# A change to a kernel

A Trainium2 kernel in raw Bass. Each change is traced through the code before it is run; then its result is given, and at the end why.

## The inputs

From the reference program:

~~~python
kernel_name = 'mk_gnn_resnorm_d1_gnn_r32_d9e19a'
~~~

The reference program's inputs, by name, type and shape:

~~~text
x: float32 [3125, 128]
src: int32 [50000]
dst: int32 [50000]
L0_gnn_q1_w: float32 [128, 256]
L0_gnn_q1_b: float32 [256]
L0_gnn_k1_w: float32 [128, 256]
L0_gnn_k1_b: float32 [256]
L0_gnn_v1_w: float32 [128, 256]
L0_gnn_v1_b: float32 [256]
L0_gnn_s1_w: float32 [128, 128]
L0_gnn_s1_b: float32 [128]
L0_gnn_q2_w: float32 [128, 256]
L0_gnn_q2_b: float32 [256]
L0_gnn_k2_w: float32 [128, 256]
L0_gnn_k2_b: float32 [256]
L0_gnn_v2_w: float32 [128, 256]
L0_gnn_v2_b: float32 [256]
L0_gnn_s2_w: float32 [128, 128]
L0_gnn_s2_b: float32 [128]
L0_gnn_lin1_w: float32 [128, 128]
L0_gnn_lin1_b: float32 [128]
L0_gnn_lin2_w: float32 [128, 128]
L0_gnn_lin2_b: float32 [128]
~~~

## The kernel

This version passes the check below. Parts that the changes do not touch are left out, as marked.

~~~python
import concourse.bass as bass
import numpy as np
from concourse import mybir
from concourse.alu_op_type import AluOpType as ALU
from contextlib import ExitStack
P = 128
NODES, EDGES, F, HEADS = 3125, 50000, 128, 2
CHUNKS = -(-EDGES // P)
BINS = -(-NODES // P)
SLOTS = BINS * P
PAD_NODE = SLOTS - 1
FULL = EDGES // P
TAIL = EDGES - FULL * P
CT = -(-CHUNKS // P)
SIZES = (26, 36, 44) + 4 * (48,) + (44, 40, 34)
STARTS = tuple(int(n) for n in np.cumsum((0,) + SIZES))
NBLK, BLK, STEPS = len(SIZES), max(SIZES), STARTS[-1]
RING = 98
UN = 4
RB, LOAD_AHEAD = 8, 4
BC = 8
GQ = 8
S_SLOTS = 9
DVE_EVERY = 6
TAIL_SLOTS = 24
NB = 3
G = 4
BR = G * HEADS + 2
BP = 32
BK = 2 * BP + BR
ENDS = 97
LATE_TILE, MASK_TILE = 10, 12
PE_AHEAD = 1
SKIP_SLOT, SKIP_EVERY = 5, 3
T_AHEAD = 2
LATE_ENDS, LATE_ROWS, LATE_DST, LATE_MASKS = 1, 1, 6, 7
LATE_BIAS_2, LATE_SKIP = 3, 5
LATE_BIAS = (2, 4, 6)
EARLY_CHUNKS = 8
NGR = -(-BINS // G)
C1 = F + 1
CW = HEADS * C1
ROW_SETS = -(-NBLK // G)
BANDS = tuple((P * t, min(P * t + P + BINS, STEPS)) for t in range(CT))
CUTS = sorted({n for band in BANDS for n in band})
REGIONS = tuple((a, b, tuple(t for t, (lo, hi) in enumerate(BANDS) if lo <= a and b <= hi)) for a, b in zip(CUTS, CUTS[1:]))
BIG = 1e30
EPS_LN = 1e-5
FAR = -1e4
BLOCK_OF = tuple(j for j in range(NBLK) for _ in range(SIZES[j]))
assert CHUNKS + BINS - 1 <= STEPS and STEPS % BC == 0 and STEPS % RB == 0
SPAN = BINS - 1
assert RING > SPAN + max(SIZES) + S_SLOTS + 1 and CHUNKS < 4 * RING
assert LATE_ROWS + 2 * (ROW_SETS - 1) < LATE_DST and LATE_MASKS + T_AHEAD + 2 <= MASK_TILE
assert LATE_MASKS + 2 + BINS <= SIZES[0] + S_SLOTS
def group(g):
    k = min(G, BINS - g * G)
    return g * G, k, k * P
def program(nc, A, out):
    f32, i32, bf16 = mybir.dt.float32, mybir.dt.int32, mybir.dt.bfloat16
    ACT = mybir.ActivationFunctionType
    AX = mybir.AxisListType.X
    x_d, src_d, dst_d = A["x"], A["src"], A["dst"]
    h_d = nc.dram_tensor("h_rows", (SLOTS, F), f32, kind="Internal").ap()
    dl_d = nc.dram_tensor("local_dst_rows", (STEPS, P), bf16, kind="Internal").ap()
    ctx = ExitStack()
    with ctx:
        def sb(name, shape, dt=f32):
            return ctx.enter_context(nc.sbuf_tensor(name, shape, dt))
        def sem(name):
            return ctx.enter_context(nc.semaphore(name))
        x_rows = sb("x_rows", [P, BINS, F])
        xT = sb("xT", [P, SLOTS])
        gathered = sb("gathered", [P, RING, C1])
        table = sb("table", [P, BINS, 3, CW], bf16)
        acc = sb("acc", [P, BINS, CW])
        def lender(whole):
            used = [0]
            def lend(shape, dt=f32):
                n = int(np.prod(shape))
                w = n // 2 if dt == bf16 else n
                v = whole[:, used[0]:used[0] + w]
                used[0] += w
                v = v if dt == f32 else v.bitcast(dt)
                if len(shape) == 2:
                    v = v.rearrange("p (a b) -> p a b", a=shape[0])
                if len(shape) == 3:
                    v = v.rearrange("p (a b c) -> p a b c", a=shape[0], b=shape[1])
                return v
            return lend
        tmp = lender(acc[:, :, :].rearrange("p t c -> p (t c)"))
# ... lines 92 to 95 left out
        before = tmp([CT, STEPS])
# ... lines 97 to 100 left out
        table_f = table[:, :, :, :].rearrange("p t a c -> p t (a c)").bitcast(f32)
        tmp = lender(table_f[:, 0:MASK_TILE, :].rearrange("p t c -> p (t c)"))
# ... lines 103 to 109 left out
        tmp = lender(table_f[:, LATE_TILE:MASK_TILE, :].rearrange("p t c -> p (t c)"))
        wlin = tmp([2, F])
        qk_bias = tmp([2, CW])
        tmp = lender(table_f[:, MASK_TILE:BINS, :].rearrange("p t c -> p (t c)"))
        dl_r = tmp([NBLK, P])[0:BLK]
        dl_rb = tmp([NBLK, P], bf16)[0:BLK]
        same = tmp([NBLK, P], bf16)[0:BLK]
        firsts = tmp([STEPS])[0:2]
        lasts = tmp([STEPS])[0:2]
        single = tmp([STEPS])[0:2]
        joined = tmp([STEPS])[0:2]
        bias_rows = tmp([G * F])[0:BP + BR]
        bias_top = tmp([G * F], bf16)[0:BP + BR]
        tmp = lender(table_f[:, 0:MASK_TILE, :].rearrange("p t c -> p (t c)"))
        skip = tmp([BINS, F])
        tmp = lender(table_f[:, MASK_TILE:BINS, :].rearrange("p t c -> p (t c)"))
        h_out = [tmp([G, F]) for _ in range(2)]
        tmp = lender(gathered[:, :, :].rearrange("p s c -> p (s c)"))
        u_n = [tmp([G * HEADS, F]) for _ in range(2)]
        uT = [tmp([HEADS, G * P]) for _ in range(2)]
        den = tmp([NGR, G * HEADS])
        rden = tmp([NGR, G * HEADS])
        stats = tmp([BINS, 6])
        mv = tmp([BINS, 2])
# ... lines 134 to 166 left out
        wskip = sb("wskip", [P, 2, F])
# ... lines 168 to 198 left out
        left = sb("left", [P, 2, CW])
        ps = ctx.enter_context(nc.psum_tensor("ps", [P, 8, 512], f32))
        bank_t = [ps[:, i, :] for i in (0, 1, 2)]
        bank_u = [ps[:, i, :] for i in (3, 4, 5)]
        bank_s, bank_r = ps[:, 6, :], ps[:, 7, :]
        bank_x = [ps[:, 0, :], ps[:, 1, :]]
        bank_h1 = ps[:, 2, :]
        bank_p = [ps[:, 3, :], ps[:, 4, :]]
        bank_b = ps[:, 5, :]
        bank_w = ps[:, 7, :]
        SEMS = """src_pad pads_set frame_set consts_set src_in edges_in src_ready src_tp src_e_ready x_in wqk_in weights_in dve_step ident_ready key_ready key_mm sel_ready columns_ready ends_mm ends_read rows_set frames_set prep_mm
        prep_copied rb_ready first_mm masks_ready ones_set bias_top_ready bias_rest weights_tp weights_tp_copied wk_bias
        bq_ready qk_mm qk_ready bias_ready wskip_ready hot_t_ready t_ready alpha_ready apart_act apart_dve whot_ready
        u_ready u_added row_tp row_ready ends_ready m_end_ready m_end_tp link_m_ready link_tp drop_ready
        shrink_ready shrink_d_ready factor_mm off_ready off_tp below_ready scan_step acc_clear
        x_tp xT_ready un_ready node_step uT_tp uT0_ready uT1_ready projected rows_read h_tp hT_ready
        skip_mm skip_read
        t_mm part1 left_ready part2 part3 var_ready std_ready shift_ready y_ready y_out""".split()
        S = {n: sem(n) for n in SEMS}
# ... lines 218 to 224 left out
        N_EDGE_DMA = 3
        N_QK_DMA = 2 * (2 + 2)
        N_WEIGHT_DMA = 2 * (3 + G + 2)
        PREP = 2 + ROW_SETS
        NAMES = [("q1", "q2"), ("k1", "k2"), ("v1", "v2"), ("s1", "s2"), ("lin1", "lin2")]
        AHEAD = {"ACT": 2, "DVE": 3}
        SCAN_LINKS = 9
        def chain(eng, s, base=0):
            n = [0]
            def link_(ins):
                n[0] += 1
                ins.then_inc(s, 1)
                eng.wait_ge(s, base + n[0])
            link_.n = n
            return link_
        def rev(t):
            return t[:, ::-1]
        def bins_of(etype, step):
            _, v = nc.values_load_multi_w_load_instructions(
                bin_i[0:1, step:step + RB], engines=[etype], min_val=0, max_val=BINS - 1,
                skip_runtime_bounds_check_because="a step's bin is step - chunk, within 0..24 by the staircase")
            return v
        def tiles_of(etype, step):
            _, v = nc.values_load_multi_w_load_instructions(
                tile_i[0:1, step:step + RB, :].rearrange("o s v -> o (s v)"), engines=[etype], min_val=0, max_val=CHUNKS,
                skip_runtime_bounds_check_because="a step's tile of nodes, within 0..24 by the staircase, and the number of "
                                                  "chunks up to its own, 1..CHUNKS")
            return [(v[2 * k].with_bounds(min_val=0, max_val=BINS - 1), (v[2 * k + 1] & 511).with_bounds(min_val=1, max_val=CHUNKS)) for k in range(RB)]
        def slots_of(etype, step):
            _, v = nc.values_load_multi_w_load_instructions(
                slot_i[0:1, step:step + RB], engines=[etype], min_val=0, max_val=RING - 1,
                skip_runtime_bounds_check_because="a chunk's slot is its number modulo RING")
            return v
        def slots():
            t = c = 0
            while c < STEPS:
                j = next((j for j in range(NBLK) if 0 <= t - STARTS[j + 1] < S_SLOTS), None)
                k = max((j for j in range(NBLK) if STARTS[j + 1] + S_SLOTS <= t), default=None)
                n = 0
                if k is not None:
                    since, width = t - STARTS[k + 1] - S_SLOTS + 1, (SIZES + (TAIL_SLOTS,))[k + 1]
                    n = min(STARTS[k] + SIZES[k] * since // width, STARTS[k + 1]) - c
                yield (t if t < STEPS else None), ((j, t - STARTS[j + 1]) if j is not None else None), range(c, c + n)
                t, c = t + 1, c + n
        def skip_group(t, late):
            g, rest = divmod(t - STEPS - SKIP_SLOT - late, SKIP_EVERY)
            return g if rest == 0 and 0 <= g < NGR else None
        by_dve = [False] * STEPS
        for a, _, cs in slots():
            for c in cs:
                by_dve[c] = a is None or c % DVE_EVERY == 1
        def made(l, c, dve):
            return l * by_dve.count(dve) + by_dve[:c + 1].count(dve)
        dl_flat = dl_d.rearrange("(o s) e -> o (s e)", o=1)
        per_layer = STEPS // BC
        def spread_rows(eng, n):
            q = n % per_layer
            eng.dma_start(dl_bc[:, n % 2, :], dl_flat[:, q * BC * P:(q + 1) * BC * P].to_broadcast([P, BC * P])
                          ).then_inc(dl_in[n % 2], 16)
        @block.sync
        def _(sp):
# ... lines 286 to 301 left out
                def bias(n):
                    return A[f"L0_gnn_{NAMES[n][l]}_b"]
# ... lines 304 to 310 left out
            def store_rows(w):
                sp.wait_ge(S["rb_ready"], w + 1)
                for j in range(G * w, min(G * (w + 1), NBLK)):
                    sp.dma_start(dl_d[STARTS[j]:STARTS[j + 1], :], dl_rb[0:SIZES[j], j, :]).then_inc(rows_out[w], 16)
            store_rows(0)
            sp.wait_ge(rows_out[0], 16 * G)
# ... lines 317 to 332 left out
            for g in range(NGR):
                t0, k, _ = group(g)
                sp.wait_ge(S["y_ready"], g + 1)
                if t0 + k < BINS:
                    sp.dma_start(out[t0 * P:(t0 + k) * P, :].rearrange("(t p) f -> p t f", p=P),
                                 x_rows[:, t0:t0 + k, :]).then_inc(S["y_out"], 16)
                else:
                    assert k == 1
                    sp.dma_start(out[t0 * P:NODES, :], x_rows[0:NODES - t0 * P, t0, :]).then_inc(S["y_out"], 16)
            sp.wait_ge(S["y_out"], 16 * NGR)
        @block.gpsimd
        def _(pool):
            def iota(t, step, n, base_step):
                return nc.gpsimd.iota(t, [[step, n]], base=0, channel_multiplier=base_step,
                                      allow_small_or_imprecise_dtypes=True)
# ... lines 348 to 350 left out
            nc.gpsimd.memset(dst_i[:, CT - 1, :], PAD_NODE).then_inc(S["pads_set"], 1)
            nc.gpsimd.memset(x_rows[:, BINS - 1, :], 0.0).then_inc(S["pads_set"], 1)
            nc.gpsimd.memset(bias_rows, 0.0).then_inc(S["pads_set"], 1)
            nc.gpsimd.memset(ends[:, :, :], 0.0)
# ... lines 355 to 361 left out
            for l, rows in enumerate((x_d, h_d)):
                if l == 1:
                    for k in range(2):
                        pool.wait_ge(h_saved[k], 16 * len(range(k, NGR, 2)))
                    nc.gpsimd.memset(gathered[:, :, F:C1], 1.0).then_inc(S["ones_set"], 1)
                for c in range(CHUNKS):
# ... lines 368 to 379 left out
        def _(act):
# ... lines 381 to 397 left out
            def row_set(w):
                act.wait_ge(S["prep_copied"], w + 2)
                nc.scalar.copy(dl_rb[:, G * w:min(G * (w + 1), NBLK), :],
                               dl_r[:, G * w:min(G * (w + 1), NBLK), :]).then_inc(S["rb_ready"], 1)
# ... lines 402 to 408 left out
            for g in range(NGR):
                t0, k, w = group(g)
                act.wait_ge(S["x_tp"], g + 1)
                nc.scalar.copy(xT[:, t0 * P:t0 * P + w], bank_x[g % 2][:, 0:w]).then_inc(S["xT_ready"], 1)
            def split(l, k):
                n = l * BINS + k
                if k < BINS:
                    if l == 0 and k == MASK_TILE:
                        act.wait_ge(S["masks_ready"], 1)
                        for w in range(ROW_SETS):
                            act.wait_ge(rows_out[w], 16 * len(range(G * w, min(G * (w + 1), NBLK))))
                    if l == 1 and k == MASK_TILE:
                        for i in range(2):
                            act.wait_ge(h_saved[i], 16 * len(range(i, NGR, 2)))
                    if l == 0 and k == LATE_TILE:
                        act.wait_ge(S["bias_ready"], 2)
                        act.wait_ge(S["wskip_ready"], 1)
                    act.wait_ge(S["t_mm"], n + 1)
                    nc.scalar.copy(table[:, k, 0, :], bank_u[n % NB][:, 0:CW]).then_inc(S["part1"], 1)
                if k >= 1:
                    act.wait_ge(S["left_ready"], n)
                    nc.scalar.copy(table[:, k - 1, 1, :], left[:, (n - 1) % 2, :]).then_inc(S["part2"], 1)
            def scan(l, j, piece):
                s, r = l * NBLK + j, SIZES[j]
                if piece == 0:
                    act.wait_ge(S["row_tp"], s + 1)
                    nc.scalar.copy(a_row[0:r, :, :].rearrange("p h e -> p (h e)"),
                                   bank_s[0:r, 0:2 * P]).then_inc(S["row_ready"], 1)
                if piece == 4:
                    act.wait_ge(S["drop_ready"], s + 1)
                    nc.scalar.activation(shrink[:, :], drop[:, 1:2], ACT.Exp,
                                         scale=-1.0).then_inc(S["shrink_ready"], 1)
                if piece == 8:
                    act.wait_ge(S["off_tp"], s + 1)
                    nc.scalar.copy(below[:, j % 2, :, 0:r], bank_s[:, 256:256 + 2 * r].rearrange("p (h e) -> p h e", h=HEADS)
                                   ).then_inc(S["below_ready"], 1)
            def split_bias(part):
                if part == 0:
                    act.wait_ge(S["weights_in"], 16 * N_WEIGHT_DMA)
                    act.wait_ge(S["frames_set"], 1)
                else:
                    act.wait_ge(S["bias_rest"], part)
                for l in range(2):
                    last = nc.scalar.copy(bias_b[BP * part:BP * part + BR, l, :], bias_rows[BP * l:BP * l + BR, :])
                if part < 2:
                    last = nc.scalar.copy(bias_top, bias_rows)
                last.then_inc(S["bias_top_ready"], 1)
            def spread_ahead(l, a):
                n = l * per_layer + a // BC + 2
                if n < 2 * per_layer:
                    act.wait_ge(S["hot_t_ready"], n - 1)
                    if l == 0 and n < per_layer:
                        w = BLOCK_OF[(n + 1) * BC - 1] // G
                        if w != BLOCK_OF[n * BC - 1] // G:
                            act.wait_ge(rows_out[w], 16 * len(range(G * w, min(G * (w + 1), NBLK))))
                    spread_rows(act, n)
            def far_apart(l, c):
                if l * STEPS + c >= UN:
                    act.wait_ge(S["whot_ready"], l * STEPS + c - UN + 1)
                nc.scalar.activation(apart[:, c % UN, :], col_b[:, :], ACT.Square,
                                     bias=ndl_e[:, c:c + 1]).then_inc(S["apart_act"], 1)
            def weigh(l, c):
                n, j = l * STEPS + c, BLOCK_OF[c]
                if c == STARTS[j]:
                    act.wait_ge(S["below_ready"], l * NBLK + j + 1)
                if by_dve[c]:
                    act.wait_ge(S["apart_dve"], made(l, c, True))
                else:
                    act.wait_ge(S["apart_act"], made(l, c, False))
# ... lines 478 to 484 left out
            for l in range(2):
                for k in range(T_AHEAD + 1):
                    split(l, k)
                for t, (a, s, cs) in enumerate(slots()):
# ... lines 489 to 494 left out
                    if a is not None and a + T_AHEAD + 1 <= BINS:
                        split(l, a + T_AHEAD + 1)
                    if a is not None and a % BC == 0:
                        spread_ahead(l, a)
                    k = None if a is None else a - LATE_MASKS - 2
                    if k is not None and 0 <= k < BINS:
                        if l == 0 and k == 0:
                            act.wait_ge(S["masks_ready"], 1)
                        nc.scalar.copy(acc[:, k, :], zeros[:, :]).then_inc(S["acc_clear"], 1)
                    if s is not None:
                        scan(l, *s)
                    for c in cs:
                        for k in range(c + AHEAD["ACT"] if c else 0, min(c + AHEAD["ACT"] + 1, STEPS)):
                            if not by_dve[k]:
                                far_apart(l, k)
                        weigh(l, c)
                for g in range(NGR + 3):
                    if g < NGR:
                        t0, k, w = group(g)
# ... lines 514 to 517 left out
                        nc.scalar.copy(ratio[:, g % 2, :], bank_w[0:BK, g % 2 * P:(g % 2 + 1) * P])
                        nc.scalar.copy(uT[g % 2][:, 0, 0:w], bank_x[g % 2][:, 0:w]).then_inc(S["uT0_ready"], 1)
                        if l == 1:
                            nc.scalar.copy(uT[g % 2][:, 1, 0:w], bank_h1[:, 0:w]).then_inc(S["uT1_ready"], 1)
                    if l == 0 and 2 <= g < NGR + 2:
                        q = g - 2
                        t0, k, w = group(q)
                        act.wait_ge(S["h_tp"], q + 1)
                        nc.scalar.copy(xT[:, t0 * P:t0 * P + w], bank_b[:, 0:w]).then_inc(S["hT_ready"], 1)
                    if l == 1 and 2 <= g < NGR + 2:
                        t0, k, _ = group(g - 2)
# ... lines 529 to 538 left out
        def _(pe):
            PE = mybir.EngineType.PE
            pe.wait_ge(S["ident_ready"], 1)
            pe.wait_ge(S["src_ready"], 1)
            nc.tensor.transpose(bank_t[0][:, 0:P], src_f[:, 0, :], ident[:, :]).then_inc(S["src_tp"], 1)
            def prepare(r):
                b = banks[max(r - 1, 0) % 2]
# ... lines 546 to 562 left out
                last.then_inc(S["prep_mm"], 1)
            def by_steps(o, rows):
                for p0, p1, ts in REGIONS:
                    for t in ts:
                        last = nc.tensor.matmul(o[:, p0:p1], rows[:, t, :], sel[:, t, p0:p1],
                                                start=(t == ts[0]), stop=(t == ts[-1]))
                return last
            def x_tiles(g):
                t0, k, w = group(g)
                if g >= 2:
                    pe.wait_ge(S["xT_ready"], g - 1)
                for t in range(k):
                    last = nc.tensor.transpose(bank_x[g % 2][:, t * P:(t + 1) * P], x_rows[:, t0 + t, :], ident[:, :])
                last.then_inc(S["x_tp"], 1)
            prepare(0)
            pe.wait_ge(S["key_ready"], 1)
            nc.tensor.matmul(bank_u[2][:, 0:CT], below_one, key[:, :], start=True, stop=False)
            nc.tensor.matmul(bank_u[2][:, 1:CT], corner, key[:, 0:CT - 1], start=False, stop=True).then_inc(S["key_mm"], 1)
            pe.wait_ge(S["src_e_ready"], 1)
            pe.wait_ge(S["wqk_in"], 16 * N_QK_DMA)
# ... lines 583 to 590 left out
            for m in range(4):
# ... lines 592 to 600 left out
                nc.tensor.matmul(bank_u[m % 2][:, 256:256 + C1], bq_wide[:, m, :], wkT[:, m, :],
                                 start=True, stop=True).then_inc(S["qk_mm"], 1)
            pe.wait_ge(S["columns_ready"], 1)
            by_steps(bank_r[0:ENDS], ends).then_inc(S["ends_mm"], 1)
# ... lines 605 to 607 left out
            def late_prepare(a):
                for w in range(1, ROW_SETS):
                    if a == LATE_ROWS + 2 * (w - 1):
                        prepare(1 + w)
                if a == LATE_DST - 1:
                    prepare(PREP - 1)
                if a == LATE_MASKS:
                    pe.wait_ge(S["prep_copied"], PREP)
                    nc.tensor.matmul(bank_r[:, 0:STEPS], ones[0:1, :], firsts[0:1], start=True, stop=True
                                     ).then_inc(S["first_mm"], 1)
            def make_t(l, k):
# ... lines 619 to 624 left out
                if k == 0 and l == 1:
                    pe.wait_ge(S["bias_ready"], 2)
                    pe.wait_ge(S["rows_read"], NGR)
                    pe.wait_ge(S["hT_ready"], NGR)
                if n >= NB:
                    pe.wait_ge(S["left_ready"], n - NB + 1)
                nc.tensor.matmul(bank_u[n % NB][:, 0:CW], xT[:, k * P:(k + 1) * P], qk[:, l, :], start=True, stop=False)
                nc.tensor.matmul(bank_u[n % NB][:, 0:CW], ones_b[:, :], bias3[:, l, :],
                                 start=False, stop=True).then_inc(S["t_mm"], 1)
            def make_skip(l, g):
                t0, k, _ = group(g)
                pe.wait_ge(S["alpha_ready"], (l + 1) * STEPS)
                if l == 0 and g == 0:
                    pe.wait_ge(S["wskip_ready"], 1)
                    pe.wait_ge(S["weights_in"], 16 * N_WEIGHT_DMA)
                if g >= 2:
                    pe.wait_ge(S["skip_read"], l * NGR + g - 1)
                for t in range(k):
                    last = nc.tensor.matmul(bank_x[g % 2][:, t * P:(t + 1) * P], xT[:, (t0 + t) * P:(t0 + t + 1) * P],
                                            wskip[:, l, :], start=True, stop=True)
                last.then_inc(S["skip_mm"], 1)
            def step_t(l, t, b, count):
                n = l * STEPS + t
                if t % BC == 0:
                    pe.wait_ge(S["hot_t_ready"], n // BC + 1)
                if n >= NB:
                    pe.wait_ge(S["alpha_ready"], n - NB + 1)
                pe.wait_ge(landed[l], count)
                for part in range(3):
                    last = nc.tensor.matmul(bank_t[n % NB][:, 0:CW], hot_t[:, n // BC % 2, t % BC, :],
                                            table[:, bass.ds(b, 1), part, :].rearrange("p o c -> p (o c)"),
                                            start=(part == 0), stop=(part == 2))
                last.then_inc(S["t_ready"], 1)
            def step_u(l, c, slot):
                n = l * STEPS + c
                if n >= NB:
                    pe.wait_ge(S["u_added"], n - NB + 1)
                pe.wait_ge(S["whot_ready"], n + 1)
                for h in range(HEADS):
                    last = nc.tensor.matmul(bank_u[n % NB][:, h * C1:(h + 1) * C1], whot[:, c % UN, h, :],
                                            gathered[:, bass.ds(slot, 1), :].rearrange("p o c -> p (o c)"),
                                            start=True, stop=True)
                last.then_inc(S["u_ready"], 1)
            def scan(l, j, piece):
                s, r = l * NBLK + j, SIZES[j]
                if piece == 0:
                    pe.wait_ge(S["alpha_ready"], l * STEPS + STARTS[j + 1])
                    for h in range(HEADS):
                        last = nc.tensor.transpose(bank_s[0:r, h * P:(h + 1) * P], alpha[:, j % 2, h, 0:r], ident[:, :])
                    last.then_inc(S["row_tp"], 1)
                if piece == 2:
                    pe.wait_ge(S["m_end_ready"], s + 1)
                    for n in range(2):
                        last = nc.tensor.transpose(bank_r[0:2, n * 64:n * 64 + r], m_end[0:r, 2 * n:2 * n + 2],
                                                   ident[0:r, 0:r])
                    last.then_inc(S["m_end_tp"], 1)
                if piece == 4:
                    pe.wait_ge(S["link_m_ready"], s + 1)
                    for n in range(2):
                        last = nc.tensor.transpose(bank_r[0:r, 256 + 2 * n:258 + 2 * n], link_m[:, n, 0:r],
                                                   ident[0:2, 0:2])
                    last.then_inc(S["link_tp"], 1)
                if piece == 6:
                    pe.wait_ge(S["shrink_d_ready"], s + 1)
                    nc.tensor.matmul(bank_r[:, 300:302], ones[:, :], shrink_d[:, :],
                                     start=True, stop=True).then_inc(S["factor_mm"], 1)
                if piece == 7:
                    pe.wait_ge(S["off_ready"], s + 1)
                    for h in range(HEADS):
                        last = nc.tensor.transpose(bank_s[:, 256 + h * r:256 + (h + 1) * r], a_off[0:r, h, :],
                                                   ident[0:r, 0:r])
                    last.then_inc(S["off_tp"], 1)
            for l in range(2):
# ... lines 698 to 700 left out
                for t, (a, s, cs) in enumerate(slots()):
# ... lines 702 to 718 left out
                        scan(l, *s)
                    for c in cs:
                        if c == 0:
                            slot = slots_of(PE, 0)
                        elif c % RB == 0:
                            slot = slot_next
                        if c % RB == RB - LOAD_AHEAD and c + LOAD_AHEAD < STEPS:
                            slot_next = slots_of(PE, c + LOAD_AHEAD)
                        step_u(l, c, slot[c % RB])
                    if skip_group(t, 0) is not None:
                        make_skip(l, skip_group(t, 0))
                for g in range(NGR + 2):
                    if g < NGR:
                        t0, k, w = group(g)
                        m = l * NGR + g
                        if g == 0:
                            pe.wait_ge(S["skip_read"], (l + 1) * NGR)
                        pe.wait_ge(S["un_ready"], m + 1)
                        if g >= 1:
                            pe.wait_ge(S["uT0_ready"], m)
                            pe.wait_ge(S["uT1_ready"], m)
                        nc.tensor.transpose(bank_w[0:3 * BP, g % 2 * P:(g % 2 + 1) * P],
                                            has[:, g % 2, :, :].rearrange("p s r -> p (s r)"), ident[:, :])
                        for h in range(HEADS):
                            for t in range(k):
                                last = nc.tensor.transpose((bank_x[g % 2], bank_h1)[h][:, t * P:(t + 1) * P],
# ... lines 745 to 773 left out
        def _(dve):
            DVE = mybir.EngineType.DVE
            V = nc.vector
# ... lines 777 to 787 left out
            def copied(r, ins):
                ins.then_inc(S["prep_copied"], 1)
# ... lines 790 to 794 left out
            V.scalar_tensor_tensor(out=key[:, :], in0=lastbin_i[:, :], scalar=1.0, in1=chunk_f[:, :],
                                   op0=ALU.add, op1=ALU.add).then_inc(S["key_ready"], 1)
            dve.wait_ge(S["key_ready"], 1)
            for t in range(CT):
# ... lines 799 to 815 left out
            V.scalar_tensor_tensor(out=ends[:, :, 96], in0=ring_f[:, 1, :], scalar=-float(RING), in1=ring_f[:, 0, :],
                                   op0=ALU.mult, op1=ALU.add).then_inc(S["columns_ready"], 1)
            V.memset(dl_r, 0.0)
            step(V.memset(ones_b[:, :], 0.0))
            for k in (0, 32, 64):
                V.memset(ones_b[k:k + 1, :], 1.0)
            def row_set(w):
                dve.wait_ge(S["prep_mm"], w + 2)
                for j in range(G * w, min(G * (w + 1), NBLK)):
                    last = V.tensor_scalar(dl_r[0:SIZES[j], j, :],
                                           banks[w % 2][0:SIZES[j], (j % G) * P:(j % G + 1) * P],
                                           part128[0:SIZES[j], 0:1], float(STARTS[j] * P), ALU.subtract, ALU.subtract)
                copied(2 + w, last)
# ... lines 829 to 832 left out
            def bias_parts(l):
                wide, row = slice(0, 65), lambda k: slice(k, k + 1)
                step(V.tensor_copy(bias3[wide, l, :], qk_bias[wide, l, :]))
                step(V.tensor_tensor(qk_bias[wide, l, :], qk_bias[wide, l, :], bias3[wide, l, :], ALU.subtract))
                V.tensor_copy(bias3[row(32), l, :], qk_bias[row(32), l, :])
                step(V.tensor_copy(bias3[row(64), l, :], qk_bias[row(64), l, :]))
                step(V.tensor_tensor(qk_bias[row(64), l, :], qk_bias[row(64), l, :], bias3[row(64), l, :], ALU.subtract))
                V.tensor_copy(bias3[row(64), l, :], qk_bias[row(64), l, :]).then_inc(S["bias_ready"], 1)
# ... lines 841 to 847 left out
            def read_ends():
                V.tensor_tensor(firsts, bank_r[0:2, 0:STEPS], step128[0:2], ALU.subtract)
                V.tensor_tensor(lasts, bank_r[32:34, 0:STEPS], step128[0:2], ALU.subtract).then_inc(S["ends_read"], 1)
                step(V.tensor_copy(bin_i[:, :], tile_i[:, :, 0]))
                V.memset(run_b[:, :], -BIG)
                V.memset(link[:, :], 0.0)
                V.memset(seg_f[:, :, 0:1], 0.0)
                V.memset(seg_b[:, :, 0:1], 0.0)
                V.memset(bias_b[:, :, :], 0.0)
                step(V.memset(has[:, :, :, :], 0.0))
                V.memset(has[:, :, :, BR - 2:BR], 1.0).then_inc(S["frames_set"], 1)
            def split(l, k):
                n = l * BINS + k
                if k < BINS:
                    dve.wait_ge(S["part1"], n + 1)
                    if n >= 2:
                        dve.wait_ge(S["part3"], n - 1)
                    V.tensor_tensor(left[:, n % 2, :], bank_u[n % NB][:, 0:CW], table[:, k, 0, :],
                                    ALU.subtract).then_inc(S["left_ready"], 1)
                if k >= 1:
                    dve.wait_ge(S["part2"], n)
                    V.tensor_tensor(table[:, k - 1, 2, :], left[:, (n - 1) % 2, :], table[:, k - 1, 1, :],
                                    ALU.subtract).then_inc(S["part3"], 1)
            def penalty(o, i):
                return V.tensor_scalar(o, i, 1.0, BIG, ALU.subtract, ALU.mult)
# ... lines 873 to 887 left out
            def first_hots():
                dve.wait_ge(S["first_mm"], 1)
                for j in range(NBLK):
                    last = V.tensor_scalar(first_hot[:, j:j + 1], bank_r[:, STARTS[j]:STARTS[j] + 1], part_f[:, 0:1], None,
                                           ALU.is_equal)
                last.then_inc(S["masks_ready"], 1)
            def late_prepare(a):
# ... lines 895 to 899 left out
                if a == LATE_SKIP:
                    dve.wait_ge(S["weights_in"], 16 * N_WEIGHT_DMA)
                    V.tensor_tensor(wskip[:, :, :], wskip[:, :, :], wlin[:, :, :], ALU.add).then_inc(S["wskip_ready"], 1)
                for w in range(1, ROW_SETS):
                    if a == LATE_ROWS + 2 * w - 1:
# ... lines 905 to 918 left out
            def one_hot_t(q):
                dve.wait_ge(dl_in[q % 2], 16 * (q // 2 + 1))
                V.tensor_scalar(hot_t[:, q % 2, :, :].rearrange("p k e -> p (k e)"), dl_bc[:, q % 2, :],
                                part_f[:, 0:1], None, ALU.is_equal).then_inc(S["hot_t_ready"], 1)
            def step_alpha(l, t, slot):
                n, j = l * STEPS + t, BLOCK_OF[t]
                if n >= 2:
                    dve.wait_ge(S["alpha_ready"], n - 1)
                dve.wait_ge(S["t_ready"], n + 1)
                for h in range(HEADS):
                    last = V.scalar_tensor_tensor(
                        out=junk[:, t % 2, h, :], in0=bank_t[n % NB][:, h * C1:(h + 1) * C1], scalar=1.0,
                        in1=gathered[:, bass.ds(slot, 1), :].rearrange("p o c -> p (o c)"), op0=ALU.mult, op1=ALU.mult,
                        accum_out=alpha[:, j % 2, h, t - STARTS[j]:t - STARTS[j] + 1])
                last.then_inc(S["alpha_ready"], 1)
            def far_apart(l, c):
                n = l * STEPS + c
                if n >= UN:
                    dve.wait_ge(S["whot_ready"], n - UN + 1)
                V.tensor_scalar(apart[:, c % UN, :], ncol_b[:, :], ndl_e[:, c:c + 1], None,
                                ALU.not_equal).then_inc(S["apart_dve"], 1)
            def read_skip(l, g):
                t0, k, w = group(g)
                dve.wait_ge(S["skip_mm"], l * NGR + g + 1)
                product = bank_x[g % 2][:, 0:w].rearrange("p (t f) -> p t f", t=k)
                if l == 0:
                    V.tensor_copy(skip[:, t0:t0 + k, :], product).then_inc(S["skip_read"], 1)
                else:
                    rows = x_rows[:, t0:t0 + k, :]
                    V.tensor_tensor(rows, rows, product, ALU.add).then_inc(S["skip_read"], 1)
            def step_add(l, c, b):
                n = l * STEPS + c
                if n >= 1:
                    dve.wait_ge(S["u_added"], n)
                dve.wait_ge(S["u_ready"], n + 1)
                bin_acc = acc[:, bass.ds(b, 1), :].rearrange("p o c -> p (o c)")
                V.tensor_tensor(bin_acc, bank_u[n % NB][:, 0:CW], bin_acc, ALU.add).then_inc(S["u_added"], 1)
            def scan(l, j, piece):
                s = l * NBLK + j
                ln = chain(dve, S["scan_step"], s * SCAN_LINKS + {1: 0, 3: 1, 5: 4, 6: 6, 7: 7}.get(piece, 0))
                p0, r = STARTS[j], SIZES[j]
                if piece == 1:
                    dve.wait_ge(S["row_ready"], s + 1)
                    for n, mask in enumerate((in_last, in_first)):
                        last = V.tensor_tensor(a_end[0:r, 2 * n:2 * n + 2, :], a_row[0:r, :, :],
                                               mask[0:r, j:j + 1, :].to_broadcast([r, HEADS, P]), ALU.add)
                    ln(last)
                    V.tensor_reduce(m_end[0:r, :], a_end[0:r, :, :], AX, ALU.max).then_inc(S["m_end_ready"], 1)
                if piece == 3:
                    dve.wait_ge(S["m_end_tp"], s + 1)
                    V.tensor_tensor_scan(run_f[:, 1:r + 1], carry_f[:, p0:p0 + r], bank_r[0:2, 0:r],
                                         run_f[:, 0:1], ALU.add, ALU.max)
                    ln(V.tensor_tensor_scan(rev(run_b[:, BLK - r:BLK]), carry_b[:, STEPS - p0 - r:STEPS - p0],
                                            rev(bank_r[0:2, 64:64 + r]),
                                            -BIG, ALU.add, ALU.max))
                    V.tensor_tensor(link_m[:, 0, 0:r], run_f[:, 0:r], linkneg[:, p0:p0 + r], ALU.add)
                    V.tensor_tensor(link_m[:, 1, 0:r], run_b[:, BLK - r + 1:BLK + 1], linkneg[:, p0 + 1:p0 + r + 1],
                                    ALU.add).then_inc(S["link_m_ready"], 1)
                    ln(V.scalar_tensor_tensor(out=drop[:, 0:1], in0=run_b[:, BLK - r:BLK - r + 1], scalar=run_f[:, 0:1],
                                              in1=run_f[:, 0:1], op0=ALU.max, op1=ALU.subtract))
                    V.tensor_tensor(drop[:, 1:2], drop[:, 0:1], link[:, p0:p0 + 1], ALU.mult).then_inc(S["drop_ready"], 1)
                    ln(V.tensor_copy(run_f[:, 0:1], run_f[:, r:r + 1]))
                if piece == 5:
                    dve.wait_ge(S["link_tp"], s + 1)
                    ln(V.tensor_copy(link_c[0:r, :], bank_r[0:r, 256:260]))
                    dve.wait_ge(S["shrink_ready"], s + 1)
                    V.tensor_scalar(shrink_d[:, :], ident[0:2, 0:2], shrink[:, 0:1], None,
                                    ALU.mult).then_inc(S["shrink_d_ready"], 1)
                    for h in range(HEADS):
                        V.tensor_tensor_scan(max_f[0:r, h, :], seg_f[0:r, j, :], a_row[0:r, h, :],
                                             link_c[0:r, h:h + 1], ALU.add, ALU.max)
                        last = V.tensor_tensor_scan(rev(max_b[0:r, h, :]), seg_b[0:r, j, :], rev(a_row[0:r, h, :]),
                                                    link_c[0:r, 2 + h:3 + h], ALU.add, ALU.max)
                    last.then_inc(S["scan_step"], 1)
                if piece == 6:
                    dve.wait_ge(S["scan_step"], s * SCAN_LINKS + 6)
                    ln(V.tensor_tensor(max_s[0:r, :, :], max_f[0:r, :, :], max_b[0:r, :, :], ALU.max))
                    V.tensor_tensor(a_off[0:r, :, :], a_row[0:r, :, :], max_s[0:r, :, :], ALU.subtract
                                    ).then_inc(S["off_ready"], 1)
                if piece == 7:
                    dve.wait_ge(S["factor_mm"], s + 1)
                    ln(V.tensor_scalar(shrink_1[:, :], bank_r[:, 300:302], 1.0, None, ALU.subtract))
                    V.tensor_scalar(factor[:, :], shrink_1[:, :], first_hot[:, j:j + 1], 1.0,
                                    ALU.mult, ALU.add).then_inc(S["scan_step"], 1)
            def rescale(l, j, b):
                s = l * NBLK + j
                dve.wait_ge(S["scan_step"], (s + 1) * SCAN_LINKS)
                if s > 0:
                    dve.wait_ge(S["u_added"], l * STEPS + STARTS[j])
                for h in range(HEADS):
                    o = acc[:, bass.ds(b, 1), h * C1:(h + 1) * C1].rearrange("p o c -> p (o c)")
                    last = V.tensor_scalar(o, o, factor[:, h:h + 1], None, ALU.mult)
                last.then_inc(S["ends_ready"], 1)
                dve.wait_ge(S["ends_ready"], s + 1)
            step(V.memset(run_f[:, 0:1], -BIG))
            for l in range(2):
# ... lines 1015 to 1021 left out
                for t, (a, s, cs) in enumerate(slots()):
# ... lines 1023 to 1045 left out
                                far_apart(l, k)
                        if c == 0:
                            b = bins_of(DVE, 0)
                        elif c % RB == 0:
                            b = b_next
                        if c % RB == RB - LOAD_AHEAD and c + LOAD_AHEAD < STEPS:
                            b_next = bins_of(DVE, c + LOAD_AHEAD)
                        if c in STARTS:
                            rescale(l, BLOCK_OF[c], b[c % RB])
                    if skip_group(t, 1) is not None:
                        read_skip(l, skip_group(t, 1))
                step_add(l, STEPS - 1, b[RB - 1])
                dve.wait_ge(S["u_added"], (l + 1) * STEPS)
                dve.wait_ge(S["skip_read"], (l + 1) * NGR)
                def normalise(g):
                    t0, k, _ = group(g)
                    m = l * NGR + g
                    sums = acc[:, t0:t0 + k, :].rearrange("p t (h c) -> p (t h) c", h=HEADS)
                    d, r = den[:, g, 0:2 * k], rden[:, g, 0:2 * k]
                    if g >= 2:
                        dve.wait_ge(S["uT_tp"], m - 1)
                    ln = chain(dve, S["node_step"], 2 * m)
                    ln(V.tensor_scalar(d, sums[:, :, F], 1e-16, float(HEADS), ALU.add, ALU.mult))
                    ln(V.reciprocal(r, d))
                    V.tensor_scalar(has[:, g % 2, :, 0:2 * k],
                                    sums[:, :, F].rearrange("p (o t) -> p o t", o=1).to_broadcast([P, 3, 2 * k]),
                                    0.0, 1.0 / HEADS, ALU.is_gt, ALU.mult)
                    V.tensor_tensor(u_n[g % 2][:, 0:2 * k, :], sums[:, :, 0:F],
                                    r.rearrange("p (t o) -> p t o", o=1).to_broadcast([P, 2 * k, F]),
                                    ALU.mult).then_inc(S["un_ready"], 1)
                normalise(0)
                for g in range(NGR + 3):
# ... lines 1078 to 1085 left out
                    if 2 <= g < NGR + 2:
# ... lines 1087 to 1089 left out
                        if l == 0:
# ... lines 1091 to 1093 left out
                            V.tensor_tensor(h_out[q % 2][:, 0:k, :], skip[:, t0:t0 + k, :],
                                            bank_p[q % 2][:, 0:w].rearrange("p (t f) -> p t f", t=k),
                                            ALU.add).then_inc(S["rows_read"], 1)
                        else:
                            rows = x_rows[:, t0:t0 + k, :]
                            V.tensor_tensor(rows, rows, bank_p[q % 2][:, 0:w].rearrange("p (t f) -> p t f", t=k),
                                            ALU.add).then_inc(S["rows_read"], 1)
                            dve.wait_ge(S["rows_read"], l * NGR + q + 1)
                            for t in range(t0, t0 + k):
# ... lines 1103 to 1107 left out
                            V.tensor_scalar(vare[:, t0:t0 + k], mv[:, t0:t0 + k, 1], EPS_LN, None,
                                            ALU.add).then_inc(S["var_ready"], 1)
                    if l == 1 and g >= 3:
                        t0, k, _ = group(g - 3)
# ... lines 1112 to 1116 left out
_INS = ["x", "src", "dst"] + [f"L0_gnn_{n}_{k}" for n in ("q1", "k1", "v1", "s1", "q2", "k2", "v2", "s2", "lin1", "lin2")
                              for k in ("w", "b")]
def kernel(**inputs):
# ... lines 1120 to 1125 left out
    for name in _INS:
        a = _np.ascontiguousarray(inputs[name])
        arrays[f"in_{name}"] = a
        args[name] = nc.dram_tensor(f"in_{name}", a.shape, _mybir.dt.from_np(a.dtype), kind="ExternalInput").ap()
    out = nc.dram_tensor("out", (NODES, F), _mybir.dt.float32, kind="ExternalOutput").ap()
# ... lines 1131 to 1134 left out
~~~

## The check

Each version is built for the chip and then run in the instruction-level simulator with its race detector on. The run must end, and the outputs must be finite and agree with the reference within bounds. A version can fail by a data race, a semaphore race, a deadlock, NaN or inf, wrong values, a read of memory that it has not written, or a refusal by the build. The simulator fills memory that was never written with NaN and refuses most reads of bytes that still belong to an earlier tile.

## Change 1, to the kernel above

~~~diff
--- before.py
+++ after.py
@@ -31,7 +31,7 @@
 ENDS = 97
 LATE_TILE, MASK_TILE = 10, 12
 PE_AHEAD = 1
-SKIP_SLOT, SKIP_EVERY = 5, 3
+SKIP_FROM, SKIP_EVERY = 64, 8
 T_AHEAD = 2
 LATE_ENDS, LATE_ROWS, LATE_DST, LATE_MASKS = 1, 1, 6, 7
 LATE_BIAS_2, LATE_SKIP = 3, 5
@@ -52,7 +52,7 @@
 SPAN = BINS - 1
 assert RING > SPAN + max(SIZES) + S_SLOTS + 1 and CHUNKS < 4 * RING
 assert LATE_ROWS + 2 * (ROW_SETS - 1) < LATE_DST and LATE_MASKS + T_AHEAD + 2 <= MASK_TILE
-assert LATE_MASKS + 2 + BINS <= SIZES[0] + S_SLOTS
+assert LATE_MASKS + 2 + BINS <= SIZES[0] + S_SLOTS < SKIP_FROM and SKIP_FROM + SKIP_EVERY * BINS < STEPS
 def group(g):
     k = min(G, BINS - g * G)
     return g * G, k, k * P
@@ -120,8 +120,7 @@
         joined = tmp([STEPS])[0:2]
         bias_rows = tmp([G * F])[0:BP + BR]
         bias_top = tmp([G * F], bf16)[0:BP + BR]
-        tmp = lender(table_f[:, 0:MASK_TILE, :].rearrange("p t c -> p (t c)"))
-        skip = tmp([BINS, F])
+        skip = xT[:, :].rearrange("p (t f) -> p t f", f=F)
         tmp = lender(table_f[:, MASK_TILE:BINS, :].rearrange("p t c -> p (t c)"))
         h_out = [tmp([G, F]) for _ in range(2)]
         tmp = lender(gathered[:, :, :].rearrange("p s c -> p (s c)"))
@@ -205,6 +204,7 @@
         bank_h1 = ps[:, 2, :]
         bank_p = [ps[:, 3, :], ps[:, 4, :]]
         bank_b = ps[:, 5, :]
+        bank_k = ps[:, 7, 384:512]
         bank_w = ps[:, 7, :]
         SEMS = """src_pad pads_set frame_set consts_set src_in edges_in src_ready src_tp src_e_ready x_in wqk_in weights_in dve_step ident_ready key_ready key_mm sel_ready columns_ready ends_mm ends_read rows_set frames_set prep_mm
         prep_copied rb_ready first_mm masks_ready ones_set bias_top_ready bias_rest weights_tp weights_tp_copied wk_bias
@@ -266,9 +266,9 @@
                     n = min(STARTS[k] + SIZES[k] * since // width, STARTS[k + 1]) - c
                 yield (t if t < STEPS else None), ((j, t - STARTS[j + 1]) if j is not None else None), range(c, c + n)
                 t, c = t + 1, c + n
-        def skip_group(t, late):
-            g, rest = divmod(t - STEPS - SKIP_SLOT - late, SKIP_EVERY)
-            return g if rest == 0 and 0 <= g < NGR else None
+        def skip_tile(a, late):
+            k, rest = divmod((a if a is not None else 0) - SKIP_FROM - late, SKIP_EVERY)
+            return k if rest == 0 and 0 <= k < BINS else None
         by_dve = [False] * STEPS
         for a, _, cs in slots():
             for c in cs:
@@ -501,6 +501,10 @@
                         if l == 0 and k == 0:
                             act.wait_ge(S["masks_ready"], 1)
                         nc.scalar.copy(acc[:, k, :], zeros[:, :]).then_inc(S["acc_clear"], 1)
+                    k = skip_tile(a, 1)
+                    if l == 0 and k is not None:
+                        act.wait_ge(S["skip_mm"], k + 1)
+                        nc.scalar.copy(skip[:, k, :], bank_k).then_inc(S["skip_read"], 1)
                     if s is not None:
                         scan(l, *s)
                     for c in cs:
@@ -631,18 +635,15 @@
                 nc.tensor.matmul(bank_u[n % NB][:, 0:CW], xT[:, k * P:(k + 1) * P], qk[:, l, :], start=True, stop=False)
                 nc.tensor.matmul(bank_u[n % NB][:, 0:CW], ones_b[:, :], bias3[:, l, :],
                                  start=False, stop=True).then_inc(S["t_mm"], 1)
-            def make_skip(l, g):
-                t0, k, _ = group(g)
-                pe.wait_ge(S["alpha_ready"], (l + 1) * STEPS)
-                if l == 0 and g == 0:
+            def make_skip(l, k):
+                n = l * BINS + k
+                if n == 0:
                     pe.wait_ge(S["wskip_ready"], 1)
                     pe.wait_ge(S["weights_in"], 16 * N_WEIGHT_DMA)
-                if g >= 2:
-                    pe.wait_ge(S["skip_read"], l * NGR + g - 1)
-                for t in range(k):
-                    last = nc.tensor.matmul(bank_x[g % 2][:, t * P:(t + 1) * P], xT[:, (t0 + t) * P:(t0 + t + 1) * P],
-                                            wskip[:, l, :], start=True, stop=True)
-                last.then_inc(S["skip_mm"], 1)
+                else:
+                    pe.wait_ge(S["skip_read"], n)
+                nc.tensor.matmul(bank_k, xT[:, k * P:(k + 1) * P], wskip[:, l, :], start=True, stop=True
+                                 ).then_inc(S["skip_mm"], 1)
             def step_t(l, t, b, count):
                 n = l * STEPS + t
                 if t % BC == 0:
@@ -725,14 +726,14 @@
                         if c % RB == RB - LOAD_AHEAD and c + LOAD_AHEAD < STEPS:
                             slot_next = slots_of(PE, c + LOAD_AHEAD)
                         step_u(l, c, slot[c % RB])
-                    if skip_group(t, 0) is not None:
-                        make_skip(l, skip_group(t, 0))
+                    if skip_tile(a, 0) is not None:
+                        make_skip(l, skip_tile(a, 0))
                 for g in range(NGR + 2):
                     if g < NGR:
                         t0, k, w = group(g)
                         m = l * NGR + g
                         if g == 0:
-                            pe.wait_ge(S["skip_read"], (l + 1) * NGR)
+                            pe.wait_ge(S["alpha_ready"], (l + 1) * STEPS)
                         pe.wait_ge(S["un_ready"], m + 1)
                         if g >= 1:
                             pe.wait_ge(S["uT0_ready"], m)
@@ -937,15 +938,9 @@
                     dve.wait_ge(S["whot_ready"], n - UN + 1)
                 V.tensor_scalar(apart[:, c % UN, :], ncol_b[:, :], ndl_e[:, c:c + 1], None,
                                 ALU.not_equal).then_inc(S["apart_dve"], 1)
-            def read_skip(l, g):
-                t0, k, w = group(g)
-                dve.wait_ge(S["skip_mm"], l * NGR + g + 1)
-                product = bank_x[g % 2][:, 0:w].rearrange("p (t f) -> p t f", t=k)
-                if l == 0:
-                    V.tensor_copy(skip[:, t0:t0 + k, :], product).then_inc(S["skip_read"], 1)
-                else:
-                    rows = x_rows[:, t0:t0 + k, :]
-                    V.tensor_tensor(rows, rows, product, ALU.add).then_inc(S["skip_read"], 1)
+            def add_skip(k):
+                dve.wait_ge(S["skip_mm"], BINS + k + 1)
+                V.tensor_tensor(x_rows[:, k, :], x_rows[:, k, :], bank_k, ALU.add).then_inc(S["skip_read"], 1)
             def step_add(l, c, b):
                 n = l * STEPS + c
                 if n >= 1:
@@ -1052,11 +1047,11 @@
                             b_next = bins_of(DVE, c + LOAD_AHEAD)
                         if c in STARTS:
                             rescale(l, BLOCK_OF[c], b[c % RB])
-                    if skip_group(t, 1) is not None:
-                        read_skip(l, skip_group(t, 1))
+                    if l == 1 and skip_tile(a, 1) is not None:
+                        add_skip(skip_tile(a, 1))
                 step_add(l, STEPS - 1, b[RB - 1])
                 dve.wait_ge(S["u_added"], (l + 1) * STEPS)
-                dve.wait_ge(S["skip_read"], (l + 1) * NGR)
+                dve.wait_ge(S["skip_read"], (l + 1) * BINS)
                 def normalise(g):
                     t0, k, _ = group(g)
                     m = l * NGR + g
~~~

### Trace

1. The hunks in order:
   - Constants: `SKIP_FROM, SKIP_EVERY = 64, 8`, and a longer assert.
   - `skip` becomes a view of `xT` and leaves `table`.
   - `bank_k = ps[:, 7, 384:512]`, in the bank of `bank_r` and `bank_w`.
   - `skip_group` becomes `skip_tile(a, late)`.
   - ACT gets a layer 0 copy `bank_k` to `skip[:, k, :]`, with waits on `skip_mm` and increments of `skip_read`.
   - PE `make_skip` works on one tile, into `bank_k`.
   - PE calls it by `a`. The tail wait becomes `alpha_ready`.
   - DVE `read_skip` becomes `add_skip`, in layer 1 only.
   - The DVE call site and its final wait change to `BINS`.

2. Constants. `STEPS` is 26+36+44+192+44+40+34 = 416, and `BINS` is 25. The assert reads 7+2+25 = 34 <= 35 < 64, and 64+200 = 264 < 416, so it holds. `skip_tile(None, 0)` gives `divmod(-64, 8)` = (-8, 0), so None; with late = 1 the rest is 7, so None. PE fires at a = 64, 72, ..., 256, and the readers at 65, 73, ..., 257. All 25 tiles are made.

3. Does the alias of `skip` on `xT` lose data? In layer 0 tile k of `xT` is read by `make_t` near the start, on the same in-order PE queue, then by `make_skip(0, k)`. ACT overwrites it after `act.wait_ge(S["skip_mm"], k + 1)`, which the matmul increments on completion. For k = 0 that is 1, for k = 12 it is 13, for k = 24 it is 25. Other tiles are untouched. Later DVE forms `h_out` from `skip`, and ACT writes the transposed rows into `xT` after `h_tp`. The PE lines for `h_tp` are left out, but a transpose of `h_out` depends on that sum. Layer 1 waits for `hT_ready` at `NGR` in `make_t`. The alias is sound on the printed lines.

4. Counts. `make_skip` waits for `skip_read` >= n, n = l*25+k: 1 at k = 1, 24 at k = 24, 25 at the first tile of layer 1, 49 at the last. ACT supplies 1 to 25, DVE 26 to 50. DVE's first increment follows `skip_mm` >= 26, hence PE's wait for 25, so the two engines' increments are ordered. The final DVE waits are for 25 and 50.

5. Could the waits form a cycle? ACT at 65 needs PE's matmul at the end of 64. PE's `step_u` there needs `whot_ready` from ACT's iteration 64, already passed. PE at 72 needs ACT's copy at 65. DVE at 65 in layer 1 needs PE's 64. Each arrow points backward in time, as far as printed.

6. Removed waits. `make_skip` held `alpha_ready`, protecting banks 0 and 1, which are `bank_t`. PE's tail now has `pe.wait_ge(S["alpha_ready"], (l + 1) * STEPS)` before writing `bank_x`. `un_ready` follows DVE's wait on all `skip_read`, so `bank_w` is not written while `bank_k` is still being read.

7. Operands and first reads. The matmul's output is 128 fp32 in one bank. `add_skip` has one PSUM input and one SBUF input, which the Trainium skill's page "PSUM — Partial Sum Buffer" allows for VectorE. The early `bank_r[:, 0:STEPS]` reaches column 416 and overlaps 384:416, but its reader `first_hots` belongs to the late preparation, long before step 64, and DVE is then waited on through `alpha_ready`. `start=True` clears written-bits over bank 7, yet the scan's products there are single matmuls or transposes, so no partial sum is lost.

8. Bank 7 is also the scan's. Scans start at t = 26, 62, 106, 154, 202, 250, and so on, nine pieces each. In bank 7 PE writes at pieces 2, 4 and 6, and DVE reads at pieces 3, 5 and 7. Against a = 64+8k:
   - 64 is piece 2 of the scan at 62, and the reader's step 65 is piece 3.
   - 112 is piece 6 of the scan at 106, and 113 is piece 7.
   - 160, 208 and 256 are piece 6 of the scans at 154, 202 and 250, and 161, 209 and 257 are piece 7.

   The columns are disjoint (0:302 against 384:512), but the bank and the quadrants are shared. The same PSUM page says that a TensorE write with a VectorE access, or a ScalarE read with a VectorE read, collides in one bank and quadrant whatever the columns.

9. Does anything order them at 64 and 65? PE in iteration 64 issues the piece 2 transposes with `m_end_tp`, then the `step_u` calls, then `make_skip`. DVE's piece 3 waits only for `dve.wait_ge(S["m_end_tp"], s + 1)` and then reads `bank_r[0:2, 0:r]`. `m_end_tp` was incremented before the `bank_k` matmul. `PE_AHEAD = 1` suggests that the t product of step 65 also precedes it; those PE and DVE loop lines are left out, so `t_ready` is not settled as an order. `step_add` waits for `u_ready`, which is likewise incremented before `make_skip`.

10. At 112 and 113: `factor_mm` is incremented before `make_skip`, and DVE's piece 7 reads `bank_r[:, 300:302]` after `factor_mm` alone, over all four quadrants. The write to `bank_k` covers all four too. No printed wait puts one before the other.

11. In layer 0 ACT's copy of `bank_k` at 65 waits for `skip_mm`, while DVE's piece 3 waits for `m_end_tp`; neither waits for the other. PE's piece 4 waits for `link_m_ready` from DVE, not for ACT's `skip_read`, so a late ACT copy can also meet that write. In layer 1 DVE does both reads itself, and only the pair with PE remains.

12. Weighing: the alias, the counts, the tail waits and the operands close. What stays open is bank 7, where the skip product and the scan run in the same steps with no printed semaphore between them. The left-out loop lines could hold an order, and disjoint columns keep values right if the accesses never coincide. The forecast is a PSUM bank conflict, first around step 64 or 65 of layer 0.

Verdict before the run: it fails with a data race (chance of passing: 38 in 100).

### Result

The version failed with a data race.

~~~text
PsumBankConflict: PSUM bank conflict (core 0): DVE READ(ps) and the earlier PE WRITE(ps) both use PSUM bank 7, partitions 0-31, and nothing orders them: the earlier instruction is PE instruction #385 and engine DVE is only synchronized with PE instructions through #382.
Prior Instruction I-13294 :  PE Matmult wait:S[weights_in]>=288 out=[dt.float32@ps_set+3968:[[4096, 128], [1, 128]]] in=[dt.float32@wskip_set:[[256, 128], [1, 128]], dt.float32@xT_set:[[3200, 128], [1, 128]]] start_tensor_calc=True stop_tensor_calc=True tile_size=(128, 128) tile_position=(0, 0)  update:S[skip_mm]++1
Current Instruction I-47705 : DVE TensorScalarPtr wait:S[m_end_tp]>=2 out=[dt.float32@run_f_set+1:[[49, 2], [1, 36]]] in=[dt.float32@carry_f_set+26:[[416, 2], [1, 36]], dt.float32@run_f_set:[[49, 2], [1, 1]], dt.float32@ps_set+3584:[[4096, 2], [1, 36]]] op0=AluOpType.add reverse0=False op1=AluOpType.max reverse1=False apply_transpose=False is_tensor_scalar_addr=False is_scalar_tensor_tensor=True is_tensor_tensor_scan=True negate_second_output=False 
~~~

## Trying a fix

Step 9 found it: the write at `ps_set+3968` with `weights_in>=288` (PE #385) is `make_skip(0, 0)`, and the DVE scan reading `ps_set+3584` has only `m_end_tp>=2`, reaching #382. A repair must separate skips from scans and order bank 7 both ways, covering steps 10 and 11 too.

~~~diff
--- before.py
+++ after.py
@@ -33,4 +33,5 @@
 PE_AHEAD = 1
 SKIP_FROM, SKIP_EVERY = 64, 8
+SKIP_STEPS = tuple(a for a in range(SKIP_FROM, STEPS, SKIP_EVERY) if all(not -2 <= a - s < 10 for s in STARTS[1:]))[:BINS]
 T_AHEAD = 2
 LATE_ENDS, LATE_ROWS, LATE_DST, LATE_MASKS = 1, 1, 6, 7
@@ -53,5 +54,5 @@
 assert RING > SPAN + max(SIZES) + S_SLOTS + 1 and CHUNKS < 4 * RING
 assert LATE_ROWS + 2 * (ROW_SETS - 1) < LATE_DST and LATE_MASKS + T_AHEAD + 2 <= MASK_TILE
-assert LATE_MASKS + 2 + BINS <= SIZES[0] + S_SLOTS < SKIP_FROM and SKIP_FROM + SKIP_EVERY * BINS < STEPS
+assert LATE_MASKS + 2 + BINS <= SIZES[0] + S_SLOTS < SKIP_FROM and len(SKIP_STEPS) == BINS and SKIP_STEPS[-1] + 1 < STEPS
 def group(g):
     k = min(G, BINS - g * G)
@@ -268,6 +269,5 @@
                 t, c = t + 1, c + n
         def skip_tile(a, late):
-            k, rest = divmod((a if a is not None else 0) - SKIP_FROM - late, SKIP_EVERY)
-            return k if rest == 0 and 0 <= k < BINS else None
+            return SKIP_STEPS.index(a - late) if a is not None and a - late in SKIP_STEPS else None
         by_dve = [False] * STEPS
         for a, _, cs in slots():
@@ -643,4 +643,6 @@
                 else:
                     pe.wait_ge(S["skip_read"], n)
+                scans = l * NBLK + sum(s <= SKIP_STEPS[k] for s in STARTS[1:])
+                pe.wait_ge(S["scan_step"], scans * SCAN_LINKS)
                 nc.tensor.matmul(bank_k, xT[:, k * P:(k + 1) * P], wskip[:, l, :], start=True, stop=True
                                  ).then_inc(S["skip_mm"], 1)
@@ -675,4 +677,7 @@
                     last.then_inc(S["row_tp"], 1)
                 if piece == 2:
+                    skips = l * BINS + sum(a < STARTS[j + 1] for a in SKIP_STEPS)
+                    if skips > 0:
+                        pe.wait_ge(S["skip_read"], skips)
                     pe.wait_ge(S["m_end_ready"], s + 1)
                     for n in range(2):
~~~

Skip steps now run from 72 to 352, 25 of them, none within pieces -2 to 9 of a scan. PE waits for `scan_step` at 9 per finished scan before each product, and for all earlier `skip_read` before piece 2, whose `m_end_tp` carries the order to DVE. The counts look reachable and every wait points backward. The left-out loop lines, or a hidden fault in the `xT` alias or the tail, remain the risk. Chance of passing: 82 in 100.

The patched version passed the check.

The run confirms the patch as a whole, in the simulator and not on a chip; no run tested a hunk alone. It cures the fault: skip products leave the scans' bank 7 steps, and `scan_step` and `skip_read` order both sides. It gives up the overlap with those pieces and the even spacing: products now run from step 72 to 352, not 64 to 256. The sentence that a repair must separate skips from scans goes too far: an order for every pair is what is needed. Separation is needed for the wait chosen here, since a product at piece 2 that waited for 9 `scan_step` of its own scan would wait for DVE pieces that need PE's pieces 4 and 6, later on the same queue.

## Why change 1 failed

The rule that decides the case goes by bank and quadrant, so disjoint columns do not help; the message and the Trainium skill's page "PSUM — Partial Sum Buffer" both have it. In the kernel before the change the skip product went to `bank_x`, banks 0 and 1, after all `alpha_ready`.

A run on a chip could go wrong: the page reports a collision error and wrong reads when such accesses coincide. Whether these two would coincide was not run.

The trace in hindsight. The forecast was right. Steps 8 and 9 decided it and hold. One claim of step 11 does not hold: PE's `step_u` at t = 65 waits for `whot_ready` of chunk 21, which by step 5 comes from ACT (the line in `weigh` is left out) after the copy of `bank_k` in ACT's same iteration, so PE's piece 4 at 66 follows that copy. Step 9 leaned on left-out loop lines and a guess from `PE_AHEAD`; the message settles that doubt for the first pair.

The pairs of steps 10 and 11 (step 112 against 113, ACT's copy against DVE's read) were not reported. The patched version has neither: its first skip is at 62 + 10 = 72, steps 104 and 112 are left out, and the waits on `scan_step` and `skip_read` order both sides. The alias, count and tail-wait findings of steps 3, 4 and 6 fit the patched version, which keeps those lines.

To carry over. When a product is moved into spare columns of a PSUM bank, list every write and read of that bank and quadrant by other engines, and check that each of them is ordered: a later one, as here, by a semaphore raised after the new write, not one raised just before it on the same queue, and an earlier one by a wait ahead of the new write.
